# A change to a kernel

A Trainium2 kernel in raw Bass. Each change is traced through the code before it is run; then its result is given, and at the end why.

## The inputs

The reference program's inputs, by name, type and shape:

~~~text
x: float32 [16, 256, 256]
itok_B_0_6: int32 [16]
L0_cond_down_w: float32 [8, 256, 128]
L0_cond_down_b: float32 [8, 128]
L0_cond_up_w: float32 [8, 128, 256]
L0_cond_up_b: float32 [8, 256]
L0_cond_ln_g: float32 [8, 256]
L0_cond_ln_b: float32 [8, 256]
L0_ffn_gate_w: float32 [256, 8]
L0_ffn_gate_b: float32 [8]
L0_ffn_sh_w1: float32 [256, 1024]
L0_ffn_sh_b1: float32 [1024]
L0_ffn_sh_w2: float32 [1024, 256]
L0_ffn_sh_b2: float32 [256]
L0_ffn_ew1: float32 [8, 256, 1024]
L0_ffn_eb1: float32 [8, 1024]
L0_ffn_ew2: float32 [8, 1024, 256]
L0_ffn_eb2: float32 [8, 256]
~~~

## The kernel

This version passes the check below. Parts that the changes do not touch are left out, as marked.

~~~python
import itertools
from contextlib import ExitStack
import concourse.bass as bass
from concourse import mybir
F32 = mybir.dt.float32
F16 = mybir.dt.float16
I32 = mybir.dt.int32
U32 = mybir.dt.uint32
ALU = mybir.AluOpType
ACT = mybir.ActivationFunctionType
AX = mybir.AxisListType
B, S, D = 16, 256, 256
NE, I = 8, 1024
# ... lines 14 to 20 stand in the diff
ROOT0 = float(0x5F3759DF)
TINY = 1e-30
RW = D + 4
NOWHERE = 1 << 20
KINDS = ["s"] * B + ["e"] * NX
NK = len(KINDS)
FE = B
LAG = 4
STEPS = B + LAG
GB = 2
GT = 2 * GB
NG = B // GB
# ... lines 33 to 39 stand in the diff
SHARED_STEP = (2, 4)
SOON = NG - 2
def unit_of(p, m):
    return 2 + 2 * p + m
def position_at(n):
    return max(p for p in range(NE) if START[p] <= n)
# ... lines 46 to 54 stand in the diff
    return [b for b in range(B) if min(b + 2, B) == s]
def masks_at(s):
    return [g for g in range(NG) if g * GB + GB - 1 in normal_at(s - 1)]
def adaln_moe(nc, x, xt, ids, wpack, vecs, gnb, gate_w, gate_b, w1, w2, b1, b2, out):
    ctx = ExitStack()
    with ctx:
        def sb(name, shape, dt):
            return ctx.enter_context(nc.sbuf_tensor(name, shape, dt))
        def sem(name):
            return ctx.enter_context(nc.semaphore(name))
        xs_d = nc.dram_tensor("xs_sorted", (ROWS, RW), I32, kind="Internal").ap()
        out_rows = out.rearrange("b s d -> (b s) d")
        arena = sb("arena", [P, NE * PW], F16)
        stage = sb("stage", [P, NS, 2048], F32)
        hh = sb("hh", [P, 2, 2048], F16)
        hl = sb("hl", [P, 2, 2048], F16)
# ... lines 71 to 83 stand in the diff
        MX = sb("MX", [P, GT, 8], F32)
        ix8 = sb("ix8", [P, GT, 8], U32)
        ixf = sb("ixf", [P, GT, 2], F32)
        Mq = sb("Mq", [P, 2, GT, NE], F32)
        Mh = sb("Mh", [P, 2, GT, NE], F16)
        Cf = sb("Cf", [P, NE], F32)
        Ch = sb("Ch", [P, NG + 1, NE], F16)
# ... lines 91 to 95 left out
        pos = sb("pos", [P, 2, NT], I32)
# ... lines 97 to 114 left out
        i_t = sb("i_t", [P, NE], I32)
        r_iota = sb("r_iota", [P, NE], F32)
        ebase = sb("ebase", [P, NE], F32)
        ip = sb("ip", [P, 1], I32)
        r_tile = sb("r_tile", [P, 2], F32)
        below = sb("below", [P, NE, NE], F32)
        key = sb("key", [P, 2, NE], F32)
        gt = sb("gt", [P, NE, NE], F32)
        perm = sb("perm", [P, NE, NE], F32)
# ... lines 124 to 135 stand in the diff
        words = arena[:, :].bitcast(F32)
        taken = itertools.accumulate((VR * 3 * D, YR * 512, 512, FR * 512, 2 * LR * RW, HR * 512, 2 * OR * D, PW // 2,
                                      AR * 513), initial=PW // 2)
        def views(width, n):
            at = next(taken)
            return [words[:, a:a + width] for a in range(at, at + n * width, width)]
        vec = views(3 * D, VR)
# ... lines 143 to 153 left out
        A = ctx.enter_context(nc.psum_tensor("A", [P, 512], F32))
        T = ctx.enter_context(nc.psum_tensor("T", [P, 512], F32))
        C = ctx.enter_context(nc.psum_tensor("C", [P, 512], F32))
# ... lines 157 to 162 left out
        def part(u):
# ... lines 164 to 166 left out
        def unit_dst(u):
            if u < 2:
                return wsh[:, u, :, :]
            return arena[:, (u - 2) * (PW // 2):(u - 1) * (PW // 2)].rearrange("p (h n) -> p h n", h=2)
        def unit_prm(u):
# ... lines 172 to 179 stand in the diff
            return (C if b // GB == NG - 1 else T)[:, 128 + 2 * NE * (b % 2):128 + 2 * NE * (b % 2 + 1)]
        def normal(b):
            return xf[b % FR].rearrange("p (j d) -> p j d", j=2)
        def rows_of(b):
            return rec[:, 2 * (b % LR):2 * (b % LR) + 2, :]
        def halves(b):
            return rows_of(b)[:, :, 0:D].bitcast(F16)
        def meta_of(g):
            at = GT * (g % (LR // GB))
            return rec[:, at:at + GT, D:RW]
        def bc(ap, shape):
            return ap.broadcast_to(shape)
        def bank_number(k, c):
            return (4 * k + c) % 3 if KINDS[k] == "s" else c
        def bank(k, c):
            return (*H, C)[bank_number(k, c)]
        def y_half(k, j):
            if k >= NK - 2 and j:
                return (H[0] if k == NK - 1 else A)[:, 0:D]
# ... lines 199 to 204 stand in the diff
        d_x = [sem(f"d_x{i}") for i in range(OR)]
        d_out = [sem(f"d_out{i}") for i in range(OR)]
        d_wp = [sem(f"d_wp{i}") for i in range(AR)]
        d_xT = [sem(f"d_xT{i}") for i in range(TR)]
        d_vec = [sem(f"d_vec{i}") for i in range(VR)]
        d_st = [sem(f"d_st{i}") for i in range(NS)]
        d_b1 = [sem(f"d_b1{i}") for i in range(2)]
        d_sc = [sem(f"d_sc{i}") for i in range(LR)]
        d_xt = [sem(f"d_xt{i}") for i in range(HR)]
        d_xg = [sem(f"d_xg{i}") for i in range(GR)]
        d_xm = [sem(f"d_xm{i}") for i in range(GR)]
        d_pr = [sem(f"d_pr{i}") for i in range(3)]
        d_b2 = [sem(f"d_b2{i}") for i in range(3)]
        p_mxr, p_mxb, p_sum = (sem("p_" + n) for n in ("mxr", "mxb", "sum"))
        p_z, p_yp, p_lg, p_rank = (sem("p_" + n) for n in ("z", "yp", "lg", "rank"))
        p_h, p_y, p_yh = (sem("p_" + n) for n in ("h", "y", "yh"))
        a_zT, a_nm, a_xhi = (sem("a_" + n) for n in ("zT", "nm", "xhi"))
        a_sum, a_high, a_g, a_hh, a_ex = (sem("a_" + n) for n in ("sum", "high", "g", "hh", "ex"))
# ... lines 223 to 230 stand in the diff
            sem("q_" + n) for n in ("xb", "yg", "xl", "acc", "tok", "b2f", "b2w", "own"))
        def wait_staged(eng, u):
            eng.wait_ge(d_st[u % NS], 16 * (u // NS + 1))
        def wait_vec(eng, b):
            eng.wait_ge(d_vec[b % VR], 16 * (b // VR + 1))
        def wait_scattered(eng, b):
            eng.wait_ge(d_sc[b % LR], 64 * (b // LR + 1))
        def wait_out(eng, b):
            eng.wait_ge(d_out[b % OR], 16 * (b // OR + 1))
        def wait_evacuated(eng, k):
            if KINDS[k] == "s":
                eng.wait_ge(v_acc, k + 1)
# ... lines 243 to 249 stand in the diff
                return w1[expert].rearrange("a (k p) n -> p (a k) n", p=P), slot.rearrange("p (k n) -> p k n", k=2)
            return w2[expert].rearrange("a (k p) n -> p (a k) n", p=P), slot.rearrange("p (k n) -> p k n", k=8)
        def sync_program(sp):
# ... lines 253 to 256 left out
            def load_adapter(b):
# ... lines 258 to 260 left out
                sp.dma_start(wpk[b % AR], wpack[bass.ds(r, 1), :, :].rearrange("a p n -> p (a n)")).then_inc(d_wp[b % AR], 16)
# ... lines 262 to 265 left out
            def load_vec(b):
# ... lines 267 to 269 left out
                sp.dma_start(vec[b % VR], vecs[bass.ds(r, 1), :].broadcast_to([P, 3 * D])).then_inc(d_vec[b % VR], 16)
# ... lines 271 to 273 left out
            def load_unit(u):
                p, m = divmod(u - 2, 2)
                sp.wait_ge(v_utab, 1)
                if u >= NS:
                    sp.wait_ge(v_low, u - NS + 1)
                else:
                    sp.wait_ge(p_z, B)
                r = sp.value_load(utab[0:1, p:p + 1], min_val=0, max_val=NE - 1)
                src, dst = stage_pair(u, bass.ds(r, 1))
                sp.dma_start(dst, src).then_inc(d_st[u % NS], 16)
                if m == 0:
# ... lines 285 to 291 stand in the diff
                    sp.wait_ge(p_h, 4 * (k - GR + 1))
                    sp.wait_ge(v_sel, n - GR + 1)
# ... lines 294 to 318 stand in the diff
                    sp.wait_ge(p_h, 4 * (b - HR + 1))
                    sp.wait_ge(p_lg, b - HR + 1)
                for j in range(2):
# ... lines 322 to 325 left out
            def pad(row):
                sp.dma_start(xs_d[row, :].rearrange("(j p) d -> p j d", p=P), bc(padt[:, :, :].bitcast(I32), [P, 2, RW])).then_inc(d_pad, 16)
# ... lines 328 to 350 left out
            for s in range(STEPS - 2):
# ... lines 352 to 359 left out
                if s == LAG + 1:
                    sp.dma_start(b2s[:, :], b2[NE:NE + 1, :].broadcast_to([P, D])).then_inc(d_b2s, 16)
# ... lines 362 to 380 left out
            for e in range(NE):
                sp.wait_ge(v_ends, 1)
# ... lines 383 to 385 left out
            load_tile_x(FE + 2)
            load_bias(FE + 2)
            store_out(B - 2)
            for k in range(FE, NK):
                n = k - FE
                if n and k + 1 < NK:
                    load_params(k + 1)
                if n == 0:
                    store_out(B - 1)
# ... lines 395 to 406 stand in the diff
            pool.wait_ge(q_set, 2)
            pool.affine_select(out=ident[:, :], in_=ident[:, :], compare_op=ALU.not_equal, fill=1.0, base=0,
                               pattern=[[-1, P]], channel_multiplier=1).then_inc(q_ident, 1)
            pool.affine_select(out=tri[:, :], in_=ones[:, :], compare_op=ALU.is_gt, fill=0.0, base=0,
                               pattern=[[1, P]], channel_multiplier=-1).then_inc(q_tri, 1)
            pool.iota(i_t[:, :], pattern=[[1, NE]], base=0, channel_multiplier=0).then_inc(q_iota, 1)
            pool.iota(ip[:, :], pattern=[[0, 1]], base=0, channel_multiplier=1).then_inc(q_iota, 1)
            def two(v):
                return bc(v.unsqueeze(1), [P, 2, D])
            def sums(b):
# ... lines 417 to 421 left out
                pool.tensor_tensor(yb[b % YR].rearrange("p (j d) -> p j d", j=2), a, two(vec[b % VR][:, 0:D]), ALU.add).then_inc(q_xb, 1)
            def affine(b):
# ... lines 424 to 426 left out
                pool.tensor_tensor(y, y, two(vec[b % VR][:, D:2 * D]), ALU.mult).then_inc(q_yg, 1)
# ... lines 428 to 431 left out
                pool.tensor_tensor(normal(b), y, two(vec[b % VR][:, 2 * D:3 * D]), ALU.add).then_inc(q_xl, 1)
            def residual(b):
                pool.wait_ge(q_xb, b + 1)
                pool.wait_ge(q_xl, b + 1)
                pool.tensor_tensor(acc2(b), acc2(b), normal(b), ALU.add).then_inc(q_acc, 1)
            def tokens(g):
# ... lines 438 to 440 left out
                pool.iota(meta_of(g)[:, :, 3:4].bitcast(I32), pattern=[[P, GT], [0, 1]], base=g * GT * P, channel_multiplier=1).then_inc(q_tok, 1)
            def scatter(b):
# ... lines 443 to 445 left out
                pool.wait_ge(v_pos, g + 1)
                pool.wait_ge(v_meta, 3 * (g + 1))
                pool.wait_ge(q_tok, g + 1)
                for j in range(2):
                    for q in range(2):
                        pool.indirect_dma_start(xs_d, bass.IndirectOffsetOnAxis(pos[:, q, 2 * b + j:2 * b + j + 1], 0),
                                                rows_of(b)[:, j, :].bitcast(I32), None).then_inc(d_sc[b % LR], 16)
            sums(0)
            for s in range(B + 2 * GB + 2):
# ... lines 455 to 461 left out
                    tokens(g)
                if 0 <= s - 2 * GB - 2 < B:
# ... lines 464 to 481 stand in the diff
                    pool.wait_ge(q_b2w, 4 * n + 2 * j + 1)
                    pool.wait_ge(q_b2f, 2 * n + j + 1)
                    pool.tensor_tensor(b2w[:, k % 4, j, :], b2w[:, k % 4, j, :], b2f[:, j, :], ALU.add).then_inc(q_b2w, 1)
            def add_rows(k):
                n = k - FE
# ... lines 487 to 493 stand in the diff
            keep_tokens(FE)
            pool.wait_ge(d_b2s, 16)
            weigh_bias(FE)
            for b in range(B - OR, B):
                wait_out(pool, b)
            for k in range(FE + 1, NK):
# ... lines 500 to 503 left out
        def scalar_program(act):
            def relu(b):
# ... lines 506 to 508 left out
                act.activation(zT[:, b % 2, :], Z, ACT.Relu, bias=wpk[b % AR][:, 512:513]).then_inc(a_zT, 1)
            def normalise(b):
                act.wait_ge(v_rs, b // 2 + 1)
                act.wait_ge(v_y, b + 1)
                for j in range(2):
                    y, at = yb[b % YR][:, j * D:(j + 1) * D], 2 * (b % 2) + j
                    t = act.activation(y, y, ACT.Identity, bias=rs[:, b // 2 % 2, 5, at:at + 1], scale=rs[:, b // 2 % 2, 4, at:at + 1])
                t.then_inc(a_nm, 1)
            def high_rows(b):
# ... lines 518 to 522 left out
                act.activation(halves(b)[:, :, 0:D], normal(b), ACT.Copy, scale=XS).then_inc(a_xhi, 1)
            def unit_sums(u):
                wait_staged(act, u)
                if u >= 2:
                    act.wait_ge(p_sum, u - 1)
                if u == unit_of(1, 0):
                    act.wait_ge(q_xl, B)
                    act.wait_ge(v_y, B)
                if u == unit_of(2, 0):
                    act.wait_ge(q_acc, B)
                    act.wait_ge(v_xlo, B)
                    act.wait_ge(p_y, B)
                    act.wait_ge(v_acc, B)
                    for b in range(B - OR, B):
                        wait_out(act, b)
                    for b in range(B - LR, B):
                        wait_scattered(act, b)
                act.activation(unit_dst(u)[:, 0, :], stage[:, u % NS, :], ACT.Abs, accum_out=part(u)).then_inc(a_sum, 1)
            def unit_high(u):
                act.wait_ge(a_sum, u + 1)
# ... lines 543 to 558 stand in the diff
                        act.wait_ge(p_y, k - 1)
                    act.activation(hh[:, k % 2, c * 512:(c + 1) * 512], bank(k, c)[:, :], ACT.Copy, scale=pr[:, 9:10]).then_inc(a_hh, 1)
            def exponentials(g):
                act.wait_ge(v_sc, 2 * (g + 1))
                if g:
                    act.wait_ge(v_meta, 3 * g)
                act.activation(EX[:, :], SC[:, :], ACT.Exp).then_inc(a_ex, 1)
            for s in range(STEPS):
# ... lines 567 to 592 left out
                if s == SHARED_STEP[1]:
                    unit_sums(1)
# ... lines 595 to 598 left out
                        exponentials(g)
                if s == STEPS - 2:
# ... lines 601 to 608 stand in the diff
                    unit_high(u)
                for u in expert_units(n, 0, 4) + expert_units(n, 1, 3):
                    unit_sums(u)
        def vector_program(dve):
            own = itertools.count(1)
            def then_own(instruction):
                instruction.then_inc(v_own, 1)
                dve.wait_ge(v_own, next(own))
            dve.memset(Ch[:, 0, :], 0.0).then_inc(v_C, 1)
            dve.memset(Cf[:, :], 0.0).then_inc(v_own, 1)
            next(own)
            then_own(dve.memset(padt[:, :, :], 0.0))
            dve.memset(padt[:, :, D + 3:D + 4].bitcast(I32), NOWHERE).then_inc(v_padt, 1)
# ... lines 622 to 627 left out
            dve.tensor_scalar(key[:, 0, :], r_iota[:, :], -1.0, float(NE - 1), ALU.mult, ALU.add).then_inc(v_own, 1)
            next(own)
            dve.tensor_copy(vals[:, 0, :], r_iota[:, :]).then_inc(v_own, 1)
            next(own)
            dve.memset(dl[:, 0, 0:NE - 1], 1.0).then_inc(v_own, 1)
            next(own)
            dve.memset(dl[:, 0:2, NE - 1:NE], 0.0).then_inc(v_own, 1)
            next(own)
            dve.memset(dl[:, 2, NE - 1:NE], 2.0 * NE * REGION).then_inc(v_own, 1)
# ... lines 637 to 645 left out
            def maxima():
                dve.wait_ge(d_small, 64)
                dve.tensor_reduce(mxs[:, 0:NE + 1], b1t[:, :, :], AX.X, ALU.max, apply_absolute_value=True).then_inc(v_own, 1)
                next(own)
                dve.tensor_reduce(mxs[:, NE + 3:NE + 4], gw[:, :, :].rearrange("p k e -> p (k e)"), AX.X, ALU.max,
                                  apply_absolute_value=True).then_inc(v_own, 1)
# ... lines 652 to 659 left out
            def row_scale():
# ... lines 661 to 665 left out
                dve.tensor_copy(prms[:, 0:8], b1t[:, NE, :]).then_inc(v_own, 1)
                next(own)
                dve.tensor_copy(vals[:, 1, :], mxa[:, 0:NE]).then_inc(v_own, 1)
# ... lines 669 to 671 left out
                dve.tensor_scalar(LS, XI, GI, None, ALU.mult).then_inc(v_own, 1)
                next(own)
                then_own(dve.tensor_scalar(gwh[:, 0, :, :], gw[:, :, :], GS, None, ALU.mult))
                dve.scalar_tensor_tensor(gwh[:, 1, :, :], gw[:, :, :], GS, gwh[:, 0, :, :], ALU.mult, ALU.subtract).then_inc(v_gw, 1)
            def unit_scale(u):
                p, m = divmod(u - 2, 2)
                pr = unit_prm(u)
# ... lines 679 to 681 left out
                if m == 0:
# ... lines 683 to 689 left out
                    pow2(HB, HI_, pr[:, 9:10], TMP2).then_inc(v_scale, 1)
                else:
                    dve.tensor_scalar(pr[:, 10:11], WI, HI_, None, ALU.mult).then_inc(v_scale, 1)
                dve.wait_ge(v_scale, u + 1)
            def unit_low(u):
                dve.wait_ge(a_high, u + 1)
                dve.scalar_tensor_tensor(unit_dst(u)[:, 1, :], stage[:, u % NS, :], scale_of(u), unit_dst(u)[:, 0, :],
                                         ALU.mult, ALU.subtract).then_inc(v_low, 1)
# ... lines 698 to 710 left out
            def roots(m):
# ... lines 712 to 715 left out
                dve.tensor_scalar(h, var, -0.5, None, ALU.mult).then_inc(v_own, 1)
# ... lines 717 to 725 left out
            def low_rows(b):
                dve.wait_ge(a_xhi, b + 1)
                dve.scalar_tensor_tensor(halves(b)[:, :, D:2 * D], normal(b), XS, halves(b)[:, :, 0:D], ALU.mult, ALU.subtract).then_inc(v_xlo, 1)
            def top_two(b):
                i = 2 * (b % GB)
                dve.wait_ge(p_lg, B if b == B - 2 else b + 1)
                dve.scalar_tensor_tensor(Lt[:, i:i + 2, :], logits_of(b).rearrange("p (i e) -> p i e", e=NE), LS,
                                         bc(gb[:, :].unsqueeze(1), [P, 2, NE]), ALU.mult, ALU.add).then_inc(v_L, 1)
                dve.wait_ge(v_L, b + 1)
                for j in range(2):
                    dve.max(MX[:, i + j, :], Lt[:, i + j, :]).then_inc(v_own, 1)
                    n = next(own)
                dve.wait_ge(v_own, n)
                for j in range(2):
                    dve.max_index(ix8[:, i + j, :], MX[:, i + j, :], Lt[:, i + j, :]).then_inc(v_own, 1)
                    n = next(own)
                dve.wait_ge(v_own, n)
            def masks(g):
                shp = [P, GT, NE]
                if g:
                    dve.wait_ge(v_meta, 3 * g)
                then_own(dve.tensor_copy(ixf[:, :, :], ix8[:, :, 0:2]))
                for q in range(2):
                    dve.tensor_tensor(Mq[:, q, :, :], bc(ixf[:, :, q:q + 1], shp), bc(r_iota[:, :].unsqueeze(1), shp),
                                      ALU.is_equal).then_inc(v_own, 1)
                    n = next(own)
                dve.wait_ge(v_own, n)
                dve.tensor_tensor(Mh[:, g % 2, :, :], Mq[:, 0, :, :], Mq[:, 1, :, :], ALU.add).then_inc(v_M, 1)
                if g:
                    dve.wait_ge(a_ex, g)
                dve.tensor_tensor(SC[:, 0:GT * NE].rearrange("p (i e) -> p i e", e=NE), Lt[:, :, :], bc(MX[:, :, 0:1], shp),
                                  ALU.subtract).then_inc(v_sc, 1)
                dve.tensor_tensor(SC[:, GT * NE:].unsqueeze(2), MX[:, :, 1:2], MX[:, :, 0:1], ALU.subtract).then_inc(v_sc, 1)
                dve.wait_ge(v_M, g + 1)
                then_own(dve.reduce_sum(At[:, 0, :], Mh[:, g % 2, :, :].rearrange("p i e -> p e i"), AX.X))
                then_own(dve.tensor_tensor(Cf[:, :], Cf[:, :], At[:, 0, :], ALU.add))
                dve.tensor_copy(Ch[:, g + 1, :], Cf[:, :]).then_inc(v_C, 1)
            def positions(g):
# ... lines 764 to 767 left out
                dve.tensor_tensor(At[:, :, :], RANK.rearrange("p (i e) -> p i e", e=NE), bc(ebase[:, :].unsqueeze(1), shp), ALU.add).then_inc(v_A, 1)
                dve.wait_ge(v_A, g + 1)
                for q in range(2):
                    dve.tensor_tensor(Mq[:, q, :, :], Mq[:, q, :, :], At[:, :, :], ALU.mult).then_inc(v_own, 1)
                    n = next(own)
                dve.wait_ge(v_own, n)
                then_own(dve.reduce_sum(posf[:, :, :], Mq[:, :, :, :], AX.X))
                dve.tensor_copy(pos[:, :, g * GT:(g + 1) * GT], posf[:, :, :]).then_inc(v_pos, 1)
            def weights(g):
# ... lines 777 to 781 left out
                dve.tensor_tensor(d, r, p2, ALU.subtract).then_inc(v_own, 1)
# ... lines 783 to 789 left out
                dve.tensor_tensor(m[:, :, 0:1], d.unsqueeze(2), s.unsqueeze(2), ALU.mult).then_inc(v_meta, 1)
                dve.tensor_tensor(m[:, :, 1:2], p2.unsqueeze(2), s.unsqueeze(2), ALU.mult).then_inc(v_meta, 1)
                dve.tensor_copy(m[:, :, 2:3], ixf[:, :, 0:1]).then_inc(v_meta, 1)
            def order():
# ... lines 794 to 797 left out
                then_own(dve.tensor_tensor(perm[:, :, :], bc(key[:, 1:2, :], shp), bc(r_iota[:, :].unsqueeze(2), shp), ALU.is_equal))
                for i in range(2):
                    dve.tensor_tensor(sel[:, i, :, :], perm[:, :, :], bc(vals[:, i:i + 1, :], shp), ALU.mult).then_inc(v_own, 1)
                    n = next(own)
                dve.wait_ge(v_own, n)
                then_own(dve.reduce_sum(srt[:, 0:2, :], sel[:, 0:2, :, :], AX.X))
                dve.tensor_copy(utab[:, :], srt[0:1, 0, :]).then_inc(v_utab, 1)
            def ends():
# ... lines 806 to 822 stand in the diff
                next(own)
# ... lines 824 to 839 stand in the diff
                if KINDS[k] == "e":
                    wait_params(dve, k)
                if act_splits(k, c):
                    dve.wait_ge(a_hh, hh_count(k, c))
                else:
                    dve.wait_ge(a_g, 8 * k + 2 * c + 2)
# ... lines 846 to 851 stand in the diff
                    dve.wait_ge(q_acc, k + 1)
                    a = acc2(k).rearrange("p j d -> p (j d)")
# ... lines 854 to 864 stand in the diff
                        dve.scalar_tensor_tensor(yo[:, k % 2, j, :], y_half(k, j), wsel[:, k % 4, 1, j:j + 1],
# ... lines 866 to 883 stand in the diff
                    maxima()
                if k >= 0:
                    split_h(k, 0)
                if s == STEPS - 1:
                    unit_low(unit_of(0, 0))
# ... lines 889 to 939 left out
                if s == B + 2:
                    tile_tables()
                if s == SHARED_STEP[1]:
                    unit_scale(1)
                if s == STEPS - 2:
                    unit_scale(unit_of(0, 0))
                if k >= 1:
                    evacuate(k - 1)
# ... lines 948 to 956 stand in the diff
                    unit_low(u)
                for u in expert_units(n, 0, 3) + expert_units(n, 1, 2):
                    unit_scale(u)
                evacuate(k - 1)
        def tensor_program(pe):
# ... lines 962 to 968 left out
            def unit_bound(u):
# ... lines 970 to 972 left out
                elif u == unit_of(0, 1):
                    pe.wait_ge(v_A, NG)
                if u:
                    pe.wait_ge(v_scale, u)
                pe.matmul(bound_of(u), part(u).broadcast_to([P, P]), ident[:, :], start=True, stop=True).then_inc(p_sum, 1)
# ... lines 978 to 995 left out
            def logits(b):
# ... lines 997 to 1000 left out
                elif b:
                    pe.wait_ge(v_L, b)
                    if b >= GB:
                        pe.wait_ge(v_A, b // GB)
# ... lines 1005 to 1010 left out
            def ranks(g):
                m = Mh[:, g % 2, :, :]
                pe.wait_ge(v_M, g + 1)
                pe.wait_ge(v_c16, 2)
                pe.wait_ge(v_C, g + 1)
# ... lines 1016 to 1020 left out
                if g >= NG - 2:
                    pe.wait_ge(v_C, g + 2)
                    t = pe.matmul(COUNT, ones16[:, :], Ch[:, g + 1, :], start=True, stop=True)
# ... lines 1024 to 1036 stand in the diff
                    wait_halves(k)
# ... lines 1038 to 1060 stand in the diff
                        pe.wait_ge(v_low, 2)
                    else:
# ... lines 1063 to 1071 stand in the diff
            for s in range(STEPS):
                k = s - LAG
                if k >= 0:
# ... lines 1075 to 1104 left out
                if k >= 1:
                    gemm2(k - 1, 0)
                if s == STEPS - 2:
                    unit_bound(unit_of(0, 0))
                if k >= 1:
                    gemm2(k - 1, 1)
            for k in range(FE, NK + 1):
# ... lines 1112 to 1123 stand in the diff
        block.scalar(scalar_program)
        block.vector(vector_program)
        block.tensor(tensor_program)
# ... lines 1127 to 1151 left out
    args.append(nc.dram_tensor("out_y", (B, S, D), F32, kind="ExternalOutput").ap())
# ... lines 1153 to 1155 left out
~~~

## The check

Each version is built for the chip and then run in the instruction-level simulator with its race detector on. The run must end, and the outputs must be finite and agree with the reference within bounds. A version can fail by a data race, a semaphore race, a deadlock, NaN or inf, wrong values, a read of memory that it has not written, or a refusal by the build. The simulator fills memory that was never written with NaN and refuses most reads of bytes that still belong to an earlier tile.

## Change 1, to the kernel above

~~~diff
--- before.py
+++ after.py
@@ -14,7 +14,9 @@
 P = 128
 NT = B * S // P
 TS = 256
-NX = 2 * B * S // TS - 1 + NE
+NF = (2 * B * S - NE * (TS - 1)) // TS + 1
+NHALF = 2 * B * S // P - 1 + NE - 2 * NF
+NX = NF + (NHALF + 1) // 2
 REGION = B * S + TS
 ROWS = NE * REGION + TS
 EXPMASK = 0x7F800000
@@ -33,7 +35,7 @@
 GR = 4
 OR, YR, VR, AR, TR, FR, LR, HR = 13, 5, 5, 5, 4, 2, 8, 5
 NS = 3
-START = [-(-p * 2 * (NG - 1) * GB * S // (NE * TS)) for p in range(NE)]
+START = [-(-p * (2 * (NG - 1) * GB * S // NE - (TS - 1)) // TS) for p in range(NE)]
 SURE = 2 * (NG - 1) * GB * S // (NE * TS)
 PW = 8192
 NU = 2 + 2 * NE
@@ -46,9 +48,19 @@
 def expert_units(n, m, late):
     return [unit_of(p, m) for p in range(1, NE) if START[p] == n + late]
 def act_splits(k, c):
-    return c == 3 or KINDS[k] == "s"
+    return c == 3 or KINDS[k] == "s" or (c == 1 and k - FE < START[NE - 1])
+def paired(k):
+    return k >= FE + NF
+def halves_of(k):
+    return range(1 if k == NK - 1 and NHALF % 2 else 2)
+def chunks_of(k):
+    return range(2 * len(halves_of(k)))
+def parts_of(k):
+    return halves_of(k) if paired(k) else range(1)
+def transfers(k, ring):
+    return 16 * sum(len(parts_of(i)) for i in range(FE, k + 1) if i % ring == k % ring)
 def hh_count(k, c):
-    return sum(act_splits(i, j) for i in range(k + 1) for j in range(4) if (i, j) <= (k, c))
+    return sum(act_splits(i, j) for i in range(k + 1) for j in chunks_of(i) if (i, j) <= (k, c))
 def shared_at(s):
     return [u for u in range(2) if SHARED_STEP[u] == s]
 def normal_at(s):
@@ -71,13 +83,13 @@
         xg = sb("xg", [P, GR, 4, TS], F16)
         xm = sb("xm", [P, GR, 2, 4], F32)
         yo = sb("yo", [P, 2, 2, D], F32)
-        b2t = sb("b2t", [P, 3, D], F32)
+        b2t = sb("b2t", [P, 3, 2, D], F32)
         b2w = sb("b2w", [P, 4, 2, D], F32)
         b2f = sb("b2f", [P, 2, D], F32)
         tok = sb("tok", [P, 4, 2], I32)
         padt = sb("padt", [P, 1, RW], F32)
         b2s = sb("b2s", [P, D], F32)
-        prm = sb("prm_t", [P, 3, 12], F32)
+        prm = sb("prm_t", [P, 3, 2, 12], F32)
         prms = sb("prms", [P, 12], F32)
         prmp = sb("prmp", [P, NE, 12], F32)
         Lt = sb("Lt", [P, GT, NE], F32)
@@ -124,12 +136,13 @@
         vals = sb("vals", [P, 3, NE], F32)
         sel = sb("sel", [P, 3, NE, NE], F32)
         srt = sb("srt", [P, 3, NE], F32)
-        ce = sb("ce", [P, 6, NE], F32)
+        ce = sb("ce", [P, 7, NE], F32)
         ci = sb("ci", [P, 2, NE], I32)
         dl = sb("dl", [P, 3, NE], F32)
         gd = sb("gd", [P, 3, NE], F32)
         ef = sb("ef", [P, 4], F32)
         etab = sb("etab", [P, 4], I32)
+        htab = sb("htab", [P, 4], I32)
         utab = sb("utab", [1, NE], I32)
         ptab = sb("ptab", [1, NE], I32)
         wsel = sb("wsel", [P, 4, 3, 2], F32)
@@ -172,8 +185,11 @@
             return prms if u < 2 else prmp[:, (u - 2) // 2, :]
         def bound_of(u):
             return (Y[u] if u < 2 else T if u % 2 else A)[:, 0:P]
-        def prm_of(k):
-            return prms if KINDS[k] == "s" else prm[:, k % 3, :]
+        def prm_of(k, j):
+            return prms if KINDS[k] == "s" else prm[:, k % 3, j if paired(k) else 0, :]
+        def tables_of(k, j):
+            n = k - FE
+            return htab[2 * (n - NF) + j:2 * (n - NF) + j + 1, :] if paired(k) else etab[n:n + 1, :]
         def acc2(b):
             return acc[:, 2 * (b % OR):2 * (b % OR) + 2, :]
         def logits_of(b):
@@ -199,6 +215,8 @@
             return Y[k % 2][:, j * D:(j + 1) * D]
         FORMER, last = {}, {}
         for k, c in itertools.product(range(NK), range(4)):
+            if c not in chunks_of(k):
+                continue
             FORMER[k, c] = last.get(bank_number(k, c))
             last[bank_number(k, c)] = 4 * k + c
         d_small, d_b2s, d_ids, d_pad, d_add = (sem("d_" + n) for n in ("small", "b2s", "ids", "pad", "add"))
@@ -223,8 +241,8 @@
         v_own = sem("v_own")
         v_padt, v_c16, v_mxs, v_mxd, v_xs, v_gw, v_y, v_rs, v_xlo, v_L = (
             sem("v_" + n) for n in ("padt", "c16", "mxs", "mxd", "xs", "gw", "y", "rs", "xlo", "L"))
-        v_scale, v_low, v_M, v_C, v_sc, v_A, v_pos, v_meta, v_ends, v_utab, v_etab = (
-            sem("v_" + n) for n in ("scale", "low", "M", "C", "sc", "A", "pos", "meta", "ends", "utab", "etab"))
+        v_scale, v_low, v_M, v_C, v_sc, v_A, v_pos, v_meta, v_ends, v_utab, v_etab, v_htab = (
+            sem("v_" + n) for n in ("scale", "low", "M", "C", "sc", "A", "pos", "meta", "ends", "utab", "etab", "htab"))
         v_lo, v_acc, v_yo, v_sel = (sem("v_" + n) for n in ("lo", "acc", "yo", "sel"))
         q_set, q_ident, q_tri, q_iota = (sem("q_" + n) for n in ("set", "ident", "tri", "iota"))
         q_xb, q_yg, q_xl, q_acc, q_tok, q_b2f, q_b2w, q_own = (
@@ -243,7 +261,12 @@
             else:
                 eng.wait_ge(v_yo, 2 * (k - FE + 1))
         def wait_params(eng, k):
-            eng.wait_ge(d_pr[k % 3], 16 * ((k - FE) // 3 + 1))
+            eng.wait_ge(d_pr[k % 3], transfers(k, 3))
+        def wait_tables(eng, k):
+            if paired(k):
+                eng.wait_ge(v_htab, 1)
+            else:
+                eng.wait_ge(v_etab, 1)
         def stage_pair(u, expert):
             slot = stage[:, u % NS, :]
             if u % 2 == 0:
@@ -285,7 +308,7 @@
                     sp.dma_start(prmp[:, p, 0:8], b1[:, bass.ds(r, 1), :].rearrange("p a n -> p (a n)")).then_inc(d_b1[p % 2], 16)
             def load_tile_x(k):
                 n = k - FE
-                sp.wait_ge(v_etab, 1)
+                wait_tables(sp, k)
                 if n >= SURE:
                     sp.wait_ge(d_pad, 16 * (NE + 1))
                 if n >= GR:
@@ -294,25 +317,30 @@
                     sp.wait_ge(q_own, n - GR + 1)
                 for b in range(B - LR, B if n >= SURE else B - GB):
                     wait_scattered(sp, b)
-                r = sp.value_load(etab[n:n + 1, 3:4], min_val=0, max_val=NE * REGION)
-                sp.dma_start(xg[:, k % GR, :, :], xs_d[bass.ds(r, TS), 0:D].bitcast(F16), transpose=True).then_inc(d_xg[k % GR], 16)
-                sp.dma_start(xm[:, k % GR, :, :].bitcast(I32),
-                             xs_d[bass.ds(r, TS), D:RW].rearrange("(j p) d -> p j d", p=P)).then_inc(d_xm[k % GR], 16)
+                rows = P if paired(k) else TS
+                for j in parts_of(k):
+                    r = sp.value_load(tables_of(k, j)[:, 3:4], min_val=0, max_val=NE * REGION)
+                    sp.dma_start(xg[:, k % GR, :, j * rows:(j + 1) * rows], xs_d[bass.ds(r, rows), 0:D].bitcast(F16),
+                                 transpose=True).then_inc(d_xg[k % GR], 16)
+                    sp.dma_start(xm[:, k % GR, j * rows // P:(j + 1) * rows // P, :].bitcast(I32),
+                                 xs_d[bass.ds(r, rows), D:RW].rearrange("(j p) d -> p j d", p=P)).then_inc(d_xm[k % GR], 16)
             def load_params(k):
                 n = k - FE
-                sp.wait_ge(v_etab, 1)
+                wait_tables(sp, k)
                 sp.wait_ge(v_scale, unit_of(position_at(n), 1) + 1)
                 if n >= 3:
                     wait_evacuated(sp, k - 3)
-                p = sp.value_load(etab[n:n + 1, 1:2], min_val=0, max_val=NE - 1)
-                sp.dma_start(prm[:, k % 3, :], prmp[:, bass.ds(p, 1), :].rearrange("p a n -> p (a n)")).then_inc(d_pr[k % 3], 16)
+                for j in parts_of(k):
+                    p = sp.value_load(tables_of(k, j)[:, 1:2], min_val=0, max_val=NE - 1)
+                    sp.dma_start(prm[:, k % 3, j, :], prmp[:, bass.ds(p, 1), :].rearrange("p a n -> p (a n)")).then_inc(d_pr[k % 3], 16)
             def load_bias(k):
                 n = k - FE
-                sp.wait_ge(v_etab, 1)
+                wait_tables(sp, k)
                 if n >= 3:
                     sp.wait_ge(q_b2w, 4 * (n - 2))
-                r = sp.value_load(etab[n:n + 1, 2:3], min_val=0, max_val=NE - 1)
-                sp.dma_start(b2t[:, k % 3, :], b2[bass.ds(r, 1), :].broadcast_to([P, D])).then_inc(d_b2[k % 3], 16)
+                for j in parts_of(k):
+                    r = sp.value_load(tables_of(k, j)[:, 2:3], min_val=0, max_val=NE - 1)
+                    sp.dma_start(b2t[:, k % 3, j, :], b2[bass.ds(r, 1), :].broadcast_to([P, D])).then_inc(d_b2[k % 3], 16)
             def transpose_rows(b):
                 sp.wait_ge(v_xlo, b + 1)
                 if b >= HR:
@@ -395,12 +423,12 @@
                 elif k + 2 < NK:
                     load_tile_x(k + 2)
                     load_bias(k + 2)
-                for u in expert_units(n, 0, 6) + expert_units(n, 1, 5):
+                for u in sorted(expert_units(n, 0, 6) + expert_units(n, 1, 4)):
                     if u >= 6:
                         load_unit(u)
             for b in range(B - OR, B):
                 wait_out(sp, b)
-            sp.wait_ge(d_add, 32 * NX)
+            sp.wait_ge(d_add, 16 * (2 * NF + NHALF))
         def gpsimd_program(pool):
             pool.memset(ident[:, :], 0.0).then_inc(q_set, 1)
             pool.memset(ones[:, :], 1.0).then_inc(q_set, 1)
@@ -464,18 +492,19 @@
                     scatter(s - 2 * GB - 2)
             def keep_tokens(k):
                 n = k - FE
-                pool.wait_ge(d_xm[k % GR], 16 * (n // GR + 1))
+                m = len(halves_of(k))
+                pool.wait_ge(d_xm[k % GR], transfers(k, GR))
                 if n >= 4:
                     pool.wait_ge(d_add, 32 * (n - 3))
-                pool.tensor_copy(tok[:, k % 4, :].unsqueeze(2), xm[:, k % GR, :, 3:4].bitcast(I32)).then_inc(q_own, 1)
+                pool.tensor_copy(tok[:, k % 4, 0:m].unsqueeze(2), xm[:, k % GR, 0:m, 3:4].bitcast(I32)).then_inc(q_own, 1)
             def weigh_bias(k):
                 n = k - FE
                 pool.wait_ge(v_sel, n + 1)
-                pool.wait_ge(d_b2[k % 3], 16 * (n // 3 + 1))
+                pool.wait_ge(d_b2[k % 3], transfers(k, 3))
                 if n >= 4:
                     wait_evacuated(pool, k - 4)
-                for j in range(2):
-                    pool.tensor_scalar(b2w[:, k % 4, j, :], b2t[:, k % 3, :], wsel[:, k % 4, 0, j:j + 1], None, ALU.mult).then_inc(q_b2w, 1)
+                for j in halves_of(k):
+                    pool.tensor_scalar(b2w[:, k % 4, j, :], b2t[:, k % 3, j if paired(k) else 0, :], wsel[:, k % 4, 0, j:j + 1], None, ALU.mult).then_inc(q_b2w, 1)
                     if n:
                         pool.wait_ge(q_b2w, 4 * n - 2 + 2 * j)
                     pool.tensor_scalar(b2f[:, j, :], b2s[:, :], wsel[:, k % 4, 2, j:j + 1], None, ALU.mult).then_inc(q_b2f, 1)
@@ -487,7 +516,7 @@
                 pool.wait_ge(q_own, n + 1)
                 if n:
                     pool.wait_ge(d_add, 32 * n)
-                for j in range(2):
+                for j in halves_of(k):
                     pool.wait_ge(v_yo, 2 * n + j + 1)
                     pool.indirect_dma_start(out_rows, bass.IndirectOffsetOnAxis(tok[:, k % 4, j:j + 1], 0), yo[:, k % 2, j, :],
                                             None, bounds_check=B * S - 1, oob_is_err=False, compute_op=ALU.add).then_inc(d_add, 16)
@@ -543,16 +572,24 @@
                 act.wait_ge(v_scale, u + 1)
                 act.activation(unit_dst(u)[:, 0, :], stage[:, u % NS, :], ACT.Copy, scale=scale_of(u)).then_inc(a_high, 1)
             def gelu(k, c):
-                pr = prm_of(k)
+                pr = prm_of(k, c // 2)
                 act.wait_ge(p_h, 4 * k + c + 1)
                 if KINDS[k] == "e":
                     wait_params(act, k)
                 else:
                     act.wait_ge(v_scale, 1)
-                for half in range(2):
-                    ch = 2 * c + half
-                    h = bank(k, c)[:, half * 256:(half + 1) * 256]
-                    act.activation(h, h, ACT.Gelu_apprx_tanh, bias=pr[:, ch:ch + 1], scale=pr[:, 8:9]).then_inc(a_g, 1)
+                if paired(k):
+                    for i in range(4):
+                        ch = 4 * (c % 2) + i
+                        h = bank(k, c)[:, i * P:(i + 1) * P]
+                        t = act.activation(h, h, ACT.Gelu_apprx_tanh, bias=pr[:, ch:ch + 1], scale=pr[:, 8:9])
+                        if i % 2:
+                            t.then_inc(a_g, 1)
+                else:
+                    for half in range(2):
+                        ch = 2 * c + half
+                        h = bank(k, c)[:, half * 256:(half + 1) * 256]
+                        act.activation(h, h, ACT.Gelu_apprx_tanh, bias=pr[:, ch:ch + 1], scale=pr[:, 8:9]).then_inc(a_g, 1)
                 if act_splits(k, c):
                     act.wait_ge(a_g, 8 * k + 2 * c + 2)
                     if k >= 2:
@@ -601,8 +638,10 @@
                     unit_sums(unit_of(0, 1))
             for k in range(FE, NK):
                 n = k - FE
-                for c in range(4):
+                for c in chunks_of(k):
                     gelu(k, c)
+                    if n == 0 and c == 1:
+                        unit_sums(unit_of(1, 0))
                 if n == 0:
                     unit_high(unit_of(0, 1))
                 for u in expert_units(n, 0, 2) + expert_units(n, 1, 1):
@@ -806,17 +845,18 @@
                 dve.tensor_tensor(ptab[:, :], vals[0:1, 2, :], ebase[0:1, :], ALU.add).then_inc(v_ends, 1)
                 then_own(dve.tensor_tensor(sel[:, 2, :, :], perm[:, :, :], bc(vals[:, 2:3, :], [P, NE, NE]), ALU.mult))
                 then_own(dve.reduce_sum(srt[:, 2, :], sel[:, 2, :, :], AX.X))
-            def tile_tables():
-                top, ahead, upto, base = (ce[:, i, :] for i in range(4))
-                then_own(dve.tensor_scalar(ci[:, 0, :], srt[:, 2, :], float(TS - 1), None, ALU.add))
-                then_own(dve.tensor_scalar(ci[:, 1, :], ci[:, 0, :], 8, None, ALU.arith_shift_right))
+            def count_tiles(rows, more, shift, upper):
+                top, ahead, upto = (ce[:, i, :] for i in range(3))
+                then_own(dve.tensor_scalar(ci[:, 0, :], rows, float(more), None, ALU.add))
+                then_own(dve.tensor_scalar(ci[:, 1, :], ci[:, 0, :], shift, None, ALU.arith_shift_right))
                 then_own(dve.tensor_copy(top, ci[:, 1, :]))
                 then_own(dve.tensor_tensor(gt[:, :, :], below[:, :, :], bc(ce[:, 0:1, :], [P, NE, NE]), ALU.mult))
                 then_own(dve.reduce_sum(ahead, gt[:, :, :], AX.X))
-                dve.tensor_tensor(upto, ahead, top, ALU.add).then_inc(v_own, 1)
-                next(own)
-                then_own(dve.tensor_scalar(base, srt[:, 0, :], float(REGION), None, ALU.mult))
-                then_own(dve.scalar_tensor_tensor(base, ahead, -float(TS), base, ALU.mult, ALU.add))
+                then_own(dve.tensor_tensor(upto, ahead, top, ALU.add))
+                then_own(dve.tensor_scalar(ce[:, 1:3, :], ce[:, 1:3, :], float(upper), None, ALU.min))
+            def table(tab, first, width):
+                ahead, upto, base = (ce[:, i, :] for i in (1, 2, 3))
+                then_own(dve.scalar_tensor_tensor(base, ahead, -float(width), first, ALU.mult, ALU.add))
                 dve.tensor_scalar(ce[:, 4, :], upto, r_tile[:, 0:1], None, ALU.is_le).then_inc(v_own, 1)
                 next(own)
                 dve.tensor_tensor(dl[:, 1, 0:NE - 1], srt[:, 0, 1:NE], srt[:, 0, 0:NE - 1], ALU.subtract).then_inc(v_own, 1)
@@ -824,16 +864,29 @@
                 then_own(dve.tensor_tensor(dl[:, 2, 0:NE - 1], base[:, 1:NE], base[:, 0:NE - 1], ALU.subtract))
                 then_own(dve.tensor_tensor(gd[:, :, :], dl[:, :, :], bc(ce[:, 4:5, :], [P, 3, NE]), ALU.mult))
                 then_own(dve.reduce_sum(ef[:, 0:3], gd[:, :, :], AX.X))
-                dve.tensor_scalar(etab[:, 0:1], ef[:, 0:1], float(PW), None, ALU.mult).then_inc(v_own, 1)
+                dve.tensor_scalar(tab[:, 0:1], ef[:, 0:1], float(PW), None, ALU.mult).then_inc(v_own, 1)
                 next(own)
-                dve.tensor_copy(etab[:, 1:2], ef[:, 0:1]).then_inc(v_own, 1)
+                dve.tensor_copy(tab[:, 1:2], ef[:, 0:1]).then_inc(v_own, 1)
                 next(own)
-                dve.tensor_tensor(etab[:, 2:3], ef[:, 1:2], srt[:, 0, 0:1], ALU.add).then_inc(v_own, 1)
+                dve.tensor_tensor(tab[:, 2:3], ef[:, 1:2], srt[:, 0, 0:1], ALU.add).then_inc(v_own, 1)
                 next(own)
-                then_own(dve.tensor_scalar(ef[:, 3:4], ef[:, 2:3], base[:, 0:1], r_tile[:, 1:2], ALU.add, ALU.add))
-                dve.tensor_scalar(etab[:, 3:4], ef[:, 3:4], float(NE * REGION), None, ALU.min).then_inc(v_etab, 1)
+                then_own(dve.tensor_scalar(ef[:, 3:4], r_tile[:, 0:1], float(width), base[:, 0:1], ALU.mult, ALU.add))
+                then_own(dve.tensor_tensor(ef[:, 3:4], ef[:, 3:4], ef[:, 2:3], ALU.add))
+                return dve.tensor_scalar(tab[:, 3:4], ef[:, 3:4], float(NE * REGION), None, ALU.min)
+            def tile_tables():
+                count_tiles(srt[:, 2, :], 0, 8, NF)
+                then_own(dve.tensor_scalar(ce[:, 5, :], srt[:, 0, :], float(REGION), None, ALU.mult))
+                table(etab, ce[:, 5, :], TS).then_inc(v_etab, 1)
+            def half_tables():
+                dve.wait_ge(v_etab, 1)
+                used, left, start = ce[:, 4, :], ce[:, 6, :], ce[:, 5, :]
+                then_own(dve.tensor_tensor(used, ce[:, 2, :], ce[:, 1, :], ALU.subtract))
+                then_own(dve.scalar_tensor_tensor(left, used, -float(TS), srt[:, 2, :], ALU.mult, ALU.add))
+                then_own(dve.scalar_tensor_tensor(start, used, float(TS), start, ALU.mult, ALU.add))
+                count_tiles(left, P - 1, 7, NHALF)
+                table(htab, start, P).then_inc(v_htab, 1)
             def split_h(k, c):
-                pr = prm_of(k)
+                pr = prm_of(k, c // 2)
                 dst = slice(c * 512, (c + 1) * 512)
                 if k >= 2:
                     dve.wait_ge(p_y, k - 1)
@@ -846,6 +899,8 @@
                     then_own(dve.tensor_scalar(hh[:, k % 2, dst], bank(k, c)[:, :], pr[:, 9:10], None, ALU.mult))
                 dve.scalar_tensor_tensor(hl[:, k % 2, dst], bank(k, c)[:, :], pr[:, 9:10], hh[:, k % 2, dst],
                                          ALU.mult, ALU.subtract).then_inc(v_lo, 1)
+            def halves_weighed(k):
+                return 4 * (k - FE) + 2 * len(halves_of(k))
             def evacuate(k):
                 if KINDS[k] == "s":
                     dve.wait_ge(p_y, k + 1)
@@ -854,11 +909,11 @@
                     dve.scalar_tensor_tensor(a, Y[k % 2][:, :], prms[:, 10:11], a, ALU.mult, ALU.add).then_inc(v_acc, 1)
                 else:
                     n = k - FE
-                    dve.wait_ge(q_b2w, 4 * n + 4)
+                    dve.wait_ge(q_b2w, halves_weighed(k))
                     if n >= 2:
                         dve.wait_ge(d_add, 32 * (n - 1))
-                    for j in range(2):
-                        if k >= NK - 2 and j == 0:
+                    for j in halves_of(k):
+                        if k >= NK - 2 and j < len(halves_of(k)) - 1:
                             dve.wait_ge(p_yh, k - NK + 3)
                         else:
                             dve.wait_ge(p_y, k + 1)
@@ -866,18 +921,26 @@
                                                  b2w[:, k % 4, j, :], ALU.mult, ALU.add).then_inc(v_yo, 1)
             def select(k):
                 n = k - FE
-                pr = prm_of(k)
-                dve.wait_ge(d_xm[k % GR], 16 * (n // GR + 1))
+                m = len(halves_of(k))
+                w = wsel[:, k % 4, :, :]
+                meta = xm[:, k % GR, 0:m, :]
+                dve.wait_ge(d_xm[k % GR], transfers(k, GR))
                 wait_params(dve, k)
                 if n >= 4:
                     dve.wait_ge(q_b2w, 4 * (n - 3))
-                then_own(dve.tensor_scalar(wsel[:, k % 4, 2, :].unsqueeze(2), xm[:, k % GR, :, 2:3], pr[:, 11:12], None, ALU.is_equal))
-                then_own(dve.tensor_tensor(wsel[:, k % 4, 0, :].unsqueeze(2), wsel[:, k % 4, 2, :].unsqueeze(2),
-                                           xm[:, k % GR, :, 0:1], ALU.mult))
-                dve.tensor_tensor(wsel[:, k % 4, 0, :].unsqueeze(2), wsel[:, k % 4, 0, :].unsqueeze(2),
-                                  xm[:, k % GR, :, 1:2], ALU.add).then_inc(v_sel, 1)
+                for j in parts_of(k):
+                    at = slice(j, j + 1) if paired(k) else slice(0, 2)
+                    dve.tensor_scalar(w[:, 2, at].unsqueeze(2), meta[:, at, 2:3], prm_of(k, j)[:, 11:12], None, ALU.is_equal).then_inc(v_own, 1)
+                    last_own = next(own)
+                dve.wait_ge(v_own, last_own)
+                then_own(dve.tensor_tensor(w[:, 0, 0:m].unsqueeze(2), w[:, 2, 0:m].unsqueeze(2), meta[:, :, 0:1], ALU.mult))
+                dve.tensor_tensor(w[:, 0, 0:m].unsqueeze(2), w[:, 0, 0:m].unsqueeze(2), meta[:, :, 1:2], ALU.add).then_inc(v_sel, 1)
                 dve.wait_ge(v_sel, n + 1)
-                then_own(dve.tensor_scalar(wsel[:, k % 4, 1, :], wsel[:, k % 4, 0, :], pr[:, 10:11], None, ALU.mult))
+                for j in parts_of(k):
+                    at = slice(j, j + 1) if paired(k) else slice(0, 2)
+                    dve.tensor_scalar(w[:, 1, at], w[:, 0, at], prm_of(k, j)[:, 10:11], None, ALU.mult).then_inc(v_own, 1)
+                    last_own = next(own)
+                dve.wait_ge(v_own, last_own)
             for s in range(STEPS):
                 k = s - LAG
                 if s == 1:
@@ -948,9 +1011,11 @@
             for k in range(FE, NK + 1):
                 n = k - FE
                 if k < NK:
-                    for c in range(4):
+                    for c in chunks_of(k):
                         split_h(k, c)
                     select(k)
+                if n == START[2]:
+                    half_tables()
                 if n == 0:
                     unit_low(unit_of(0, 1))
                 for u in expert_units(n, 0, 2) + expert_units(n, 1, 1):
@@ -1024,13 +1089,13 @@
                 t.then_inc(p_rank, 1)
             register = {}
             def find_weights(k):
-                n = k - FE
-                pe.wait_ge(v_etab, 1)
-                register[k] = pe.value_load(etab[n:n + 1, 0:1], min_val=0, max_val=(NE - 1) * PW)
-            def weights_of(k, m, h, at, width):
+                wait_tables(pe, k)
+                for j in parts_of(k):
+                    register[k, j] = pe.value_load(tables_of(k, j)[:, 0:1], min_val=0, max_val=(NE - 1) * PW)
+            def weights_of(k, j, m, h, at, width):
                 if KINDS[k] == "s":
                     return wsh[:, m, h, at:at + width]
-                return arena[:, bass.ds(register[k] + ((2 * m + h) * 2048 + at), width)]
+                return arena[:, bass.ds(register[k, j if paired(k) else 0] + ((2 * m + h) * 2048 + at), width)]
             def gemm1(k, c):
                 if KINDS[k] == "s":
                     x = xTs[:, k % HR, :, :]
@@ -1038,23 +1103,28 @@
                     pe.wait_ge(v_low, 1)
                 else:
                     x = xg[:, k % GR, :, :]
-                    pe.wait_ge(d_xg[k % GR], 16 * ((k - FE) // GR + 1))
+                    pe.wait_ge(d_xg[k % GR], transfers(k, GR))
                     pe.wait_ge(v_low, unit_of(position_at(k - FE), 0) + 1)
                 if FORMER[k, c] is None:
                     if KINDS[k] == "e":
                         pe.wait_ge(a_zT, B)
                 else:
                     pe.wait_ge(v_lo, FORMER[k, c] + 1)
-                for half in range(2):
-                    col = (2 * c + half) * P
+                j, n = (c // 2, 4) if paired(k) else (0, 2)
+                width = 512 // n
+                for part in range(n):
+                    col = ((c % 2 if paired(k) else c) * n + part) * P
                     terms = [(q, h, v) for q in range(2) for h, v in ((0, 0), (0, 1), (1, 0))]
                     for i, (q, h, v) in enumerate(terms):
-                        t = pe.matmul(bank(k, c)[:, half * 256:(half + 1) * 256], weights_of(k, 0, h, q * 1024 + col, P),
-                                      x[:, 2 * v + q, :], start=i == 0, stop=i == 5)
+                        t = pe.matmul(bank(k, c)[:, part * width:(part + 1) * width], weights_of(k, j, 0, h, q * 1024 + col, P),
+                                      x[:, 2 * v + q, j * width:(j + 1) * width], start=i == 0, stop=i == 5)
                 t.then_inc(p_h, 1)
             def gemm2(k, j):
+                if paired(k):
+                    pe.wait_ge(v_lo, 4 * k + 2 * j + 2)
+                elif j == 0:
+                    pe.wait_ge(v_lo, 4 * k + 4)
                 if j == 0:
-                    pe.wait_ge(v_lo, 4 * k + 4)
                     if k >= 2:
                         wait_evacuated(pe, k - 2)
                     if KINDS[k] == "s":
@@ -1063,9 +1133,9 @@
                         pe.wait_ge(v_low, unit_of(position_at(k - FE), 1) + 1)
                 for ch in range(8):
                     for n, (hx, h) in enumerate(((hh, 0), (hh, 1), (hl, 0))):
-                        t = pe.matmul(y_half(k, j), hx[:, k % 2, ch * 256 + j * P:ch * 256 + (j + 1) * P],
-                                      weights_of(k, 1, h, ch * D, D), start=ch == 0 and n == 0, stop=ch == 7 and n == 2)
-                if j == 1:
+                        at = j * 1024 + ch * P if paired(k) else ch * 256 + j * P
+                        t = pe.matmul(y_half(k, j), hx[:, k % 2, at:at + P], weights_of(k, j, 1, h, ch * D, D), start=ch == 0 and n == 0, stop=ch == 7 and n == 2)
+                if j == len(halves_of(k)) - 1:
                     t.then_inc(p_y, 1)
                 elif k >= NK - 2:
                     t.then_inc(p_yh, 1)
@@ -1112,12 +1182,12 @@
                 n = k - FE
                 if k < NK:
                     find_weights(k)
-                    for c in range(4):
+                    for c in chunks_of(k):
                         gemm1(k, c)
                     for u in expert_units(n, 0, 3) + expert_units(n, 1, 2):
                         unit_bound(u)
-                gemm2(k - 1, 0)
-                gemm2(k - 1, 1)
+                for j in halves_of(k - 1):
+                    gemm2(k - 1, j)
         block = ctx.enter_context(nc.Block())
         block.sync(sync_program)
         block.gpsimd(gpsimd_program)
~~~

### Trace

1. The hunks, in order.
- Constants: NF = (8192-2040)//256+1 = 25, NHALF = 64-1+8-50 = 21, NX = 25+11 = 36, NK = 52 (was 55). START becomes 0,3,6,8,11,13,16,18.
- Helpers: `paired`, `halves_of`, `chunks_of`, `parts_of`, `transfers`; `act_splits` gains c==1 for n<18.
- Buffers: b2t, prm double; ce grows to 7 rows; htab is new; semaphore v_htab is new.
- `FORMER` skips absent chunks. `wait_params` and the loads use one DMA per part for paired tiles; `wait_tables` awaits v_htab for them. The unit loading schedule changes.
- Pool: keep_tokens copies `len(halves_of(k))` columns, weigh_bias and add_rows loop over `halves_of(k)`; the d_add total that SP awaits changes.
- Act: gelu uses four 128-column pieces when paired; `unit_sums(unit_of(1, 0))` moves to n=0, c=1.
- DVE: count_tiles, table, half_tables, evacuate, select.
- PE: registers per half, gemm1 and gemm2 layouts, per-half waits.

2. Counts of tiles. Sum of floor(c/256) is at least ceil(6152/256) = 25, so 25 full tiles always exist. The remainder is 1792 rows over 8 experts, at most floor((1792+8*127)/128) = 21 halves. NHALF fits; tile k=51 has one half and `chunks_of` gives 0,1.

3. Tables. For full tiles `count_tiles(srt[:, 2, :], 0, 8, NF)` gives floors, clipped to 25. half_tables takes used = upto-ahead, left = count-256*used, start += 256*used, then (left+127)>>7. `used` in ce row 4 is read before `table` overwrites it. Base is start-128*ahead, and the address adds 128*tile, clipped to NE*REGION. Rows past the end number at most 127. Correct. v_htab is incremented at n=6, and SP first needs it at n=23.

4. Do the unit schedules deadlock or go out of order? Lows on DVE: u3 at 0, u4 1, u5 2, u6 4, u7 5, u8 6, u9 7, u10 9, and u17 at 17. SP loads: u6 at 0 waits low3 (0); u7, u8 at 2 wait low4 (1), low5 (2); u9 at 4 waits low6 (4); u12 at 7 waits low9 (7); u17 at 14 waits low14 (14). Each stall needs only tiles and parameters already issued by SP. Act sums: u4, u5 at 0, u6 2, u7 3, u8 4, u9 5, u17 15; each follows its load and bound(u-2). Merged lists never put a later unit first, and SP sorts. gemm1 at n=3 waits v_low 5, from DVE n=1. START[1]-4 = -1 would lose the sums of unit 4, but `if n == 0 and c == 1` supplies them. The early arena write for unit 4 covers words 4096 to 5120, inside vec, and is behind q_xl and v_y. Unit 5 reaches word 8192, touching yb[0], which the same waits cover. The loads of units up to 5 are left out.

5. DMA counts. For ring 4, k=41 is the first paired tile; its slot has seen k=17,21,...,37, six transfers, then two, so `transfers` = 128. The loads increment d_xg, d_xm, d_pr and d_b2 once per part, matching. Reuse waits on p_h, v_sel, q_own, v_yo or q_b2w come after the readers' own waits.

6. PSUM and hh. Paired c=2: j=1, bank 2, four 128-column groups in turn; each start clears the bank's bits only after the earlier group is complete, so values stay. hh position is c*512+i*128 = j*1024+ch*128, and gemm2 reads `j * 1024 + ch * P`. v_lo for j=0 is 4k+2, for j=1 4k+4. The local name `part` in gemm1 does not reach unit_bound. At k=50, j=0 increments p_yh to 1, awaited as k-NK+3 = 1; k=51 increments p_y to 52, awaited as k+1 = 52. These close. In gelu, a_g rises on i=1 and i=3; ScalarE is strict FIFO, so the earlier piece is finished too.

7. select and bias. Paired at = slice(j, j+1), operands [P,1,1]; m=1 at the last tile. q_b2w goes to 4n+2 for k=51, as `halves_weighed` asks. keep_tokens at n waits d_add 32*(n-3), right for tok ring 4. The final total is 35*2+1 = 71 halves, 1136 = 16*(50+21).

8. The destination of the adds. add_rows reads: `pool.wait_ge(d_add, 32 * n)`, then `for j in halves_of(k): pool.wait_ge(v_yo, 2 * n + j + 1)` and `pool.indirect_dma_start(out_rows, ... compute_op=ALU.add).then_inc(d_add, 16)`. Between j=0 and j=1 only v_yo is awaited, not d_add. Could the two name one row? In a 256-row tile both halves held one expert, and a token picks an expert once, so rows differed. In a paired tile half 2(n-25) and half 2(n-25)+1 come from htab rows that may belong to different experts.

9. Run it at n=25: halves 0 and 1. If the experts up to A have an odd number of left halves in all, say three, halves 2 and 3 in n=26 lie on experts A and B. A token whose top two are A and B has a row in both regions. Leftover rows are the last ranks of each expert, so where an expert is not cut by the clip at 25 its halves come from the last tokens of the batch, where about one token in 28 picks a given pair. Over eleven pairs, several spanning experts, a shared token is very likely. The v_yo wait for j=1 orders the computation of yo only; the j=0 DMA may still be in flight.

10. Does the queue order them? "DMA: Bandwidth & Descriptors" in the Trainium skill says an accumulating DMA reads its destination and writes later with nothing holding the bytes, the same ring included, and that only the completion semaphore orders two DMAs. Nothing closes this. Between tiles, d_add 32*n does close it.

11. Other operands. The transpose destination `xg[:, k % GR, :, j * rows:(j + 1) * rows]` is [P,4,128], offset 256 bytes, 2-byte type, 128 partitions; legal by the constraints stated. All transposes printed issue from SP. PE keeps 46 register values instead of 39; the limit is not shown. SBUF grows about 3.3 KB; the total cannot be formed with lines missing.

12. Weighing. The schedule, counts, tables and layouts hold. The one unclosed place is the pair of accumulates into out_rows for halves of different experts: two accesses to the same DRAM row with no order. It depends on the routing data and on whether the detector resolves indirect rows, but overlap is likely. The forecast is a data race reported on out_y; the remaining chance is that the detector does not see indirect adds on one queue.

Verdict before the run: it fails with a data race (chance of passing: 27 in 100).

### Result

The version failed with a data race.

~~~text
RaceCondition: Single-core race (core 0)
READ(out_y) without proper synchronization with prior op WRITE(out_y) that updates d_add to 848, but this READ only waited on d_add >= 832. Both are SDMA packets (numbered per (queue, engine) ring, over the whole run, in the order their producers registered them): prior is packet #116 on SWDGE queue 0 (qPoolDynamic) engine 6; current is packet #117 on SWDGE queue 0 (qPoolDynamic) engine 1: different SDMA engines of one queue, and nothing but a waited semaphore orders packets across engines. Remedy: wait the earlier DMA's semaphore before issuing the later one, or keep every packet of one desti [cut]
Prior Instruction I-5348 :  PL DMACopy out=[dt.float32@out_y_set:[[256, 4096], [1, 256]]] in=[dt.float32@yo_set:[[1024, 128], [1, 256]], dt.int32@tok_set+4:[[8, 128], [1, 1]], R[Pool_val_4095_5346]] queue=qPoolDynamic mode=Copy oob_is_err=False cce_op=AluOpType.add single_packet=False ant_dge_precooked=False  update:S[d_add]+=16
Current Instruction I-5352 :  PL DMACopy out=[dt.float32@out_y_set:[[256, 4096], [1, 256]]] in=[dt.float32@yo_set+256:[[1024, 128], [1, 256]], dt.int32@tok_set+5:[[8, 128], [1, 1]], R[Pool_val_4095_5350]] queue=qPoolDynamic mode=Copy oob_is_err=False cce_op=AluOpType.add single_packet=False ant_dge_precooked=False  update:S[d_add]+=16
~~~

## Trying a fix

Steps 8 to 10 found this. The message is tile n = 26 in `add_rows`: its wait is 32 * 26 = 832, the j = 0 add raises `d_add` to 848, and the j = 1 add (I-5352) waits for no more than 832.

~~~diff
--- before.py
+++ after.py
@@ -519,4 +519,6 @@
                 for j in halves_of(k):
                     pool.wait_ge(v_yo, 2 * n + j + 1)
+                    if paired(k) and j:
+                        pool.wait_ge(d_add, 32 * n + 16)
                     pool.indirect_dma_start(out_rows, bass.IndirectOffsetOnAxis(tok[:, k % 4, j:j + 1], 0), yo[:, k % 2, j, :],
                                             None, bounds_check=B * S - 1, oob_is_err=False, compute_op=ALU.add).then_inc(d_add, 16)
~~~

The second add of a paired tile now issues only after `d_add` reaches 32 * n + 16, which is the full count of the first, so the read follows the write. Full tiles hold one expert and keep their form. The first add needs nothing later on the Pool queue, so the wait cannot deadlock, and no count or space changes. What remains is a fault in the last tiles, such as the single half at k = 51, or wrong values. Chance of passing: 88 in 100.

The patched version passed the check.

The run confirms that the added wait on `d_add` ends the race and that no other fault trips the check; the patched version was not run on a chip. The patch cures the fault. It gives up the overlap of the two adds in every paired tile that has two halves, also where both halves belong to one expert and would need no order.

## Why change 1 failed

The deciding rule is on the Trainium skill's page "DMA: Bandwidth & Descriptors": an accumulating DMA reads its destination and writes it later, and nothing holds the bytes in between. Before the change each 256-row tile held one expert, so the rows that it added, padding rows being dropped by the bounds check, named distinct tokens and the same missing wait did no harm. On a chip an expert's contribution could be lost (not run).

The trace in hindsight. Steps 8 to 10 decided it. Steps 8 and 10 hold, and so does what step 9 says of two experts in one tile. Step 9 is false in "Over eleven pairs": there are eleven paired tiles, but NHALF = 21 makes ten pairs and one single half. The recounts of NF, NHALF, START, `transfers`, the 46 registers and the total of 1136 hold. Step 9's one token in 28 was an estimate, and steps 4 and 11 leaned on left-out lines. The result settles the doubt of step 12: the detector does follow indirect accumulates on one queue.

To carry over. When work units are regrouped, as here so that one iteration may mix experts, check whether an accumulating DMA can now touch bytes that another DMA in flight accesses, and if it can, look for a wait on the earlier one's full completion count between them.
